# Adjacency tile loads of the three sweeps shared between the SP and ACT DMA queues, with ACT's sweep-1 row loop unrolled

A Trainium2 kernel in raw Bass, reviewed for correctness before it was run.

## The reference

~~~python
import numpy as np
import jax
import jax.numpy as jnp
def _softmax(x, axis=-1):
    return jax.nn.softmax(x, axis=axis)
def _gelu(x):
    return jax.nn.gelu(x, approximate=True)
def _silu(x):
    return jax.nn.silu(x)
def _sigmoid(x):
    return jax.nn.sigmoid(x)
def _layernorm(x, axis=-1, eps=1e-05):
    m = jnp.mean(x, axis=axis, keepdims=True)
    v = jnp.var(x, axis=axis, keepdims=True)
    return (x - m) / jnp.sqrt(v + eps)
def _scatter_add(tgt, idx, src, axis=0):
    return tgt.at[idx].add(src)
def _segment_sum(src, seg, n):
    return jax.ops.segment_sum(src, seg, n)
kernel_name = 'mk_adj_resnorm_d2_adj_r2_eb8da8'
def setup_inputs(seed: int=0):
    np.random.seed(seed)
    _w = jnp.asarray
    def _rec_inputs():
        import jax
        import jax.numpy as jnp
        _gk = jax.random.key(seed)
        x = 0.0001732 + 1 * jax.random.normal(jax.random.fold_in(_gk, 1), (5120, 64), jnp.float32)
        _a = jax.random.bernoulli(jax.random.fold_in(_gk, 2), 0.0015625, (5120, 5120))
        _af = _a.astype(jnp.float32)
        _af = _af * jax.random.uniform(jax.random.fold_in(_gk, 3), (5120, 5120), jnp.float32, 0.05, 0.02)
        adj = _af
        return (x, adj)
    x, adj = _rec_inputs()
    def _L0_gnn_setup():
        import jax, jax.numpy as jnp
        import numpy as np
        N_USERS = 2048
        N_ITEMS = 3072
        EMB = 64
        LN_EPS = 1e-05
        key = jax.random.key(seed)
        ks = jax.random.split(key, 10)
        N = N_USERS + N_ITEMS
        ego = jax.random.normal(ks[0], (N, EMB), jnp.float32)
        adj = (jax.random.uniform(ks[1], (N, N), jnp.float32) < 0.01).astype(jnp.float32) * 0.02
        xav = float(np.sqrt(6.0 / (EMB + EMB)))
        W_u = jax.random.uniform(ks[2], (EMB, EMB), jnp.float32, -xav, xav)
        W_i = jax.random.uniform(ks[3], (EMB, EMB), jnp.float32, -xav, xav)
        diag_u = jax.random.uniform(ks[4], (N_USERS,), jnp.float32, 0.99, 1.01)
        diag_i = jax.random.uniform(ks[5], (N_ITEMS,), jnp.float32, 0.99, 1.01)
        par_u = jax.random.uniform(ks[6], (2,), jnp.float32, 0.0, 0.99)
        par_i = jax.random.uniform(ks[7], (2,), jnp.float32, 0.0, 0.99)
        ln_gamma = jnp.ones((EMB,), jnp.float32)
        ln_beta = jnp.zeros((EMB,), jnp.float32)
        return {'ego_embeddings': ego, 'adj': adj, 'W_u': W_u, 'diag_u': diag_u, 'par_u': par_u, 'W_i': W_i, 'diag_i': diag_i, 'par_i': par_i, 'ln_gamma': ln_gamma, 'ln_beta': ln_beta}
    _L0_gnn_all = _L0_gnn_setup()
    _L0_gnn_in = {k: v for k, v in _L0_gnn_all.items() if k in ('W_u', 'diag_u', 'par_u', 'W_i', 'diag_i', 'par_i', 'ln_gamma', 'ln_beta')}
    del _L0_gnn_all
    def _L1_gnn_setup():
        import jax, jax.numpy as jnp
        import numpy as np
        N, IN_F, OUT_F, K = (8192, 64, 64, 4)
        key = jax.random.key(seed)
        k1, k2, k3 = jax.random.split(key, 3)
        x = jax.random.normal(k1, (N, IN_F), dtype=jnp.float32)
        L_scaled = jax.random.normal(k2, (N, N), dtype=jnp.float32) / np.sqrt(N)
        fan_in, fan_out = (K * IN_F, OUT_F)
        bound = np.sqrt(6.0 / (fan_in + fan_out))
        weight = jax.random.uniform(k3, (K, IN_F, OUT_F), dtype=jnp.float32, minval=-bound, maxval=bound)
        bias = jnp.zeros((OUT_F,), dtype=jnp.float32)
        return {'x': x, 'L_scaled': L_scaled, 'weight': weight, 'bias': bias}
    _L1_gnn_all = _L1_gnn_setup()
    _L1_gnn_in = {k: v for k, v in _L1_gnn_all.items() if k in ('weight', 'bias')}
    del _L1_gnn_all
    return {'x': x, 'adj': adj, 'L0_gnn_W_u': _L0_gnn_in['W_u'], 'L0_gnn_diag_u': _L0_gnn_in['diag_u'], 'L0_gnn_par_u': _L0_gnn_in['par_u'], 'L0_gnn_W_i': _L0_gnn_in['W_i'], 'L0_gnn_diag_i': _L0_gnn_in['diag_i'], 'L0_gnn_par_i': _L0_gnn_in['par_i'], 'L0_gnn_ln_gamma': _L0_gnn_in['ln_gamma'], 'L0_gnn_ln_beta': _L0_gnn_in['ln_beta'], 'L1_gnn_weight': _L1_gnn_in['weight'], 'L1_gnn_bias': _L1_gnn_in['bias']}
def reference(x, adj, L0_gnn_W_u, L0_gnn_diag_u, L0_gnn_par_u, L0_gnn_W_i, L0_gnn_diag_i, L0_gnn_par_i, L0_gnn_ln_gamma, L0_gnn_ln_beta, L1_gnn_weight, L1_gnn_bias):
    import jax
    import jax.numpy as jnp
    def _L0_gnn_ref(ego_embeddings, adj, W_u, diag_u, par_u, W_i, diag_i, par_i, ln_gamma, ln_beta):
        import jax, jax.numpy as jnp
        import numpy as np
        N_USERS = 2048
        N_ITEMS = 3072
        EMB = 64
        LN_EPS = 1e-05
        nu = diag_u.shape[0]
        res = ego_embeddings
        ego_u = ego_embeddings[:nu]
        ego_i = ego_embeddings[nu:]
        u = par_u[0] * par_u[1] * (diag_u[:, None] * ego_u @ W_u) + ego_u
        i = par_i[0] * par_i[1] * (diag_i[:, None] * ego_i @ W_i) + ego_i
        e = jnp.concatenate([u, i], axis=0)
        h = adj @ (adj.T @ e)
        mu = jnp.mean(h, axis=-1, keepdims=True)
        var = jnp.var(h, axis=-1, keepdims=True)
        out = (h - mu) * jax.lax.rsqrt(var + LN_EPS) * ln_gamma + ln_beta + res
        return out
    def _L1_gnn_ref(x, L_scaled, weight, bias):
        import jax, jax.numpy as jnp
        import numpy as np
        N, IN_F, OUT_F, K = (8192, 64, 64, 4)
        Tx_prev2 = x
        Tx_prev1 = L_scaled @ x
        out = Tx_prev2 @ weight[0]
        if K > 1:
            out = out + Tx_prev1 @ weight[1]
        for k in range(2, K):
            Tx_curr = 2.0 * (L_scaled @ Tx_prev1) - Tx_prev2
            out = out + Tx_curr @ weight[k]
            Tx_prev2, Tx_prev1 = (Tx_prev1, Tx_curr)
        return out + bias
    x = _layernorm(x + _L0_gnn_ref(x, adj, L0_gnn_W_u, L0_gnn_diag_u, L0_gnn_par_u, L0_gnn_W_i, L0_gnn_diag_i, L0_gnn_par_i, L0_gnn_ln_gamma, L0_gnn_ln_beta), axis=-1)
    x = _layernorm(x + _L1_gnn_ref(x, adj, L1_gnn_weight, L1_gnn_bias), axis=-1)
    return x
_drawn_inputs = setup_inputs
def setup_inputs(seed=0):
    import zlib
    import numpy as np
    out = dict(_drawn_inputs(seed))
    spreads = {'L0_gnn_ln_gamma': (1.0, 0.2), 'L0_gnn_ln_beta': (0.0, 0.1), 'L1_gnn_bias': (0.0, 0.1)}
    factors = {'L0_gnn_diag_u': 8.0, 'L0_gnn_W_i': 6.213, 'L0_gnn_diag_i': 8.0}
    for name, (base, spread) in spreads.items():
        noise = np.random.default_rng([zlib.crc32(name.encode()), seed]).standard_normal(out[name].shape)
        drawn = base * np.exp(spread * noise) if base else spread * noise
        out[name] = jnp.asarray(drawn.astype(out[name].dtype))
    for name, factor in factors.items():
        out[name] = (out[name] * factor).astype(out[name].dtype)
    return out
~~~

## The kernel before

This version passed the check below.

Parts that the change does not touch are left out, as marked.

~~~python
from contextlib import ExitStack
import concourse.bass as bass
from concourse import mybir
F32 = mybir.dt.float32
BF16 = mybir.dt.bfloat16
ALU = mybir.AluOpType
ACT = mybir.ActivationFunctionType
AX = mybir.AxisListType.X
P = 128
H = 64
PH = 2 * H
Q32 = 32
BANK = 512
PW = 256
PB = PW // P
NQ = P // Q32
EPS = 1e-5
RAW = 4
TURNED = 2
MORE_RAW = 3
MORE_TURNED = 2
AT = 2
DMA = 16
def resnorm_chebyshev(nc, x, adj, W_u, diag_u, par_u, W_i, diag_i, par_i, gamma, beta, weight, bias, out):
    N = adj.shape[0]
    NU = diag_u.shape[0]
    NB = N // P
    NG = N // BANK
    NJ = N // PW
    GB = BANK // P
    NS = NG // 2
    SB = 2 * GB
    UB = NU // P
    assert x.shape[1] == H and N % (2 * BANK) == 0 and NU % P == 0 and NG % 2 == 0 and NJ % 2 == 0
    assert (2 * NG) % RAW == 0 and (2 * NG) % TURNED == 0 and UB % 2 == 0
    with ExitStack() as ctx:
        def sb(name, shape, dt=F32):
            return ctx.enter_context(nc.sbuf_tensor(name, shape, dt))
        def sem(name):
            return ctx.enter_context(nc.semaphore(name))
# ... lines 41 to 93 left out
        banks = [ctx.enter_context(nc.psum_tensor(f"bank{i}", [P, BANK], F32)) for i in range(8)]
# ... lines 95 to 98 left out
        back_bank = banks[5]
        odd_bank = banks[4]
        pt_bank = banks[4]
        o_bank = banks[3]
# ... lines 103 to 136 left out
        w_cleared = sem("w_cleared")
        raw_loaded = [sem(f"raw_loaded{k}") for k in range(RAW + MORE_RAW + 1)]
        tile_turned = sem("tile_turned")
        tile_used = sem("tile_used")
        fold_cleared = sem("fold_cleared")
        odd_copied = sem("odd_copied")
        row_copied = sem("row_copied")
        diag_used = sem("diag_used")
        u_copied = sem("u_copied")
        u_back = sem("u_back")
        u_written = sem("u_written")
        row_kept = sem("row_kept")
        row_back = sem("row_back")
        row_written = sem("row_written")
# ... lines 151 to 160 left out
        SEGS = [NS - 1 - k for k in range(NS)]
        DOWN = [NG - 1 - k for k in range(NG)]
        TILED = NS - 1
        ITEMS = TILED * PB
        T1 = TILED * NG
        assert TILED == RAW and T1 % RAW == 0 and TILED // 2 * GB <= ITEMS and ITEMS % AT == 0
        sweep2 = [(g, c) for g in DOWN for c in range(NG - 1, g, -1)]
        ROWS3 = [g for k in range(NG // 2) for g in (NG - 1 - k, k)]
        sweep3 = [(g, c) for g in ROWS3 for c in range(g, -1, -1)]
        FINISH = 4
        END3 = [sum(g + 1 for g in ROWS3[:i + 1]) for i in range(NG)]
        PAIR = 2 * NG
        first_rows = [(g, DOWN[k + i]) for k in range(0, NG, 2) for g in range(2) for i in range(2)]
        T2 = T1 + NG * NG
        late_tiles = sweep2 + sweep3
        row_end = {n: T1 + ((n + 1) * NG if n else PAIR - 2) for n in range(NG)}
        ROWS1, ROWS2 = NG, 2 * NG - 1
        for n in range(ROWS1, ROWS2 + NG):
            row_end[n] = row_end[n - 1] + (n - ROWS1 + 1 if n < ROWS2 else ROWS3[n - ROWS2] + 1)
        def place1(g, c, n):
            return TURNED + g % 2 if g == c else n % TURNED
        def late_slots(n):
            found = []
            for base, count in ((RAW, RAW + MORE_RAW + 1), (TURNED, TURNED + MORE_TURNED)):
                slot = n % count
                before = T2 // base if slot < base else 0
                last = T2 + n - count if n >= count else (T2 - base + slot if slot < base else None)
                found += [slot, before + n // count, last]
            return found
        def by_chunk(a, width):
            return a.rearrange("p (k f) -> p k f", f=width)
        def wide(a, count):
            return a.rearrange("p (k o) -> p k o", o=1).to_broadcast([P, count, H])
        def quarter(a, g, q):
            return a[BANK * g + P * q:BANK * g + P * (q + 1), :].rearrange("(c j) f -> j c f", j=Q32)
        def chunk_order(a):
            return a.rearrange("p (q c j) -> p c q j", q=NQ, j=Q32)
        def split(a):
            return a.rearrange("p (c q j) -> p c q j", q=NQ, j=Q32)
        block = ctx.enter_context(nc.Block())
        @block.sync
        def _(sp):
            sp.dma_start(diag_rows[0:UB, :], diag_u.rearrange("(b p) -> b p", p=P)).then_inc(consts_loaded, DMA)
            sp.dma_start(diag_rows[UB:NB, :], diag_i.rearrange("(b p) -> b p", p=P)).then_inc(consts_loaded, DMA)
            sp.dma_start(e[:, :, :], x.rearrange("(b p) f -> p b f", p=P)).then_inc(x_loaded, DMA)
            sp.wait_ge(w_cleared, 1)
            for k, a in enumerate((W_u, W_i)):
                for half in range(2):
                    rows_of = slice(H * half, H * (half + 1))
                    sp.dma_start(w_pair[rows_of, k, rows_of], a).then_inc(consts_loaded, DMA)
            for k, a in enumerate((par_u, par_i)):
                sp.dma_start(par[:, 2 * k:2 * k + 2], a.rearrange("(o n) -> o n", o=1).to_broadcast([P, 2]))\
                    .then_inc(consts_loaded, DMA)
            seg_rows = adj.rearrange("(s b p) c -> s p b c", p=P, b=SB)
            block_rows = adj.rearrange("(b i) c -> i b c", i=Q32)
            tile_rows = adj.rearrange("(g b i) c -> g i b c", b=BANK // Q32, i=Q32)
            def load_tile(slot, last, first_block, column):
                if last is not None:
                    sp.wait_ge(tile_turned, last + 1 + RAW)
                for q in (3, 1, 2, 0):
                    sp.dma_start(raw[slot][Q32 * q:Q32 * (q + 1), :].rearrange("p (b c) -> p b c", c=P),
                                 block_rows[:, bass.ds(first_block, BANK // Q32), column + P * q:column + P * (q + 1)])\
                        .then_inc(raw_loaded[slot], DMA)
            def load_layer0_tile(k, last, column):
                if last is not None:
                    sp.wait_ge(tile_turned, last + 1 + RAW)
                for q in range(NQ):
                    sp.dma_start(raw[k][Q32 * q:Q32 * (q + 1), :].rearrange("p (b c) -> p b c", c=P),
                                 tile_rows[2 * SEGS[k] + 1][:, :, bass.ds(column + P * q, P)])\
                        .then_inc(raw_loaded[k], DMA)
            def load_panel(slot, uses, column, tiles=(), first=False):
                for k, s in enumerate(SEGS):
                    if k < TILED:
                        sp.wait_ge(seg_done, (uses * 2 + slot) * TILED + (k + 1))
                    elif not first:
                        sp.wait_ge(low_made, uses * 2 + (slot - 1))
                    sp.dma_start(panels[slot][:, s * SB:(s + 1) * SB, :], seg_rows[s][:, :, bass.ds(column, PW)])\
                        .then_inc(seg_loaded[slot][s], DMA)
                    if tiles and k in (1, 3):
                        load_layer0_tile(*tiles[k // 2])
            load_panel(0, 0, 0, first=True)
            load_panel(1, 0, PW, [(0, None, 0), (1, None, 0)], first=True)
            with sp.Fori(2, NJ // 2 + 1) as pair:
                end = sp.snap(pair * BANK)
                for slot in range(2):
                    load_panel(slot, pair - 1, end + (slot - 2) * PW,
                               [((2 * slot + 2 + n) % RAW, (pair - 1) * TILED + (2 * slot - 2 + n - RAW),
                                 end + (slot - 2) * BANK) for n in range(2)])
            for n in range(2, TILED):
                load_layer0_tile(n, T1 - TILED + n - RAW, (NG - 1) * BANK)
            for n, (g, c) in enumerate(first_rows):
                load_tile(n % RAW, T1 + n - RAW, g * (BANK // Q32), c * BANK)
            with sp.Fori(1, NG // 2) as two:
                for n in range(PAIR):
                    load_tile(n % RAW, two * PAIR + (T1 + n - RAW), (two * 2 + n // NG) * (BANK // Q32),
                              DOWN[n % NG] * BANK)
            for n, (g, c) in enumerate(late_tiles):
                slot, _, last = late_slots(n)[0:3]
                load_tile(slot, last, g * (BANK // Q32), c * BANK)
        @block.gpsimd
        def _(pool):
            nc.gpsimd.memset(ident[:, :], 0.0).then_inc(pool_step, 1)
            nc.gpsimd.memset(both[:, :], 0.0).then_inc(pool_step, 1)
            pool.wait_ge(pool_step, 2)
            nc.gpsimd.affine_select(out=ident[:, :], in_=ident[:, :], compare_op=ALU.not_equal, fill=1.0,
# ... lines 266 to 273 left out
            for k, a in enumerate((gamma, beta, bias)):
                pool.dma_start(rows[:, k, :], a.rearrange("(o f) -> o f", o=1).to_broadcast([P, H]))\
                    .then_inc(late_loaded, DMA)
            for k in range(2):
                pool.dma_start(w[H * k:H * (k + 1), :, :], weight.rearrange("k i o -> i k o"))\
                    .then_inc(late_loaded, DMA)
            for g in range(NG):
                for q in range(NQ):
                    pool.dma_start(xq[Q32 * q:Q32 * (q + 1), g * GB:(g + 1) * GB, :], quarter(x, g, q))\
                        .then_inc(xq_loaded, DMA)
            nc.gpsimd.memset(terms[:, :, H:3 * H], 0.0).then_inc(zeroed, 1)
            pool.wait_ge(late_loaded, DMA * 5)
            pool.wait_ge(xq_loaded, DMA * NG * NQ)
            nc.gpsimd.tensor_tensor(out=xq[:, :, :], in0=xq[:, :, :], in1=xq[:, :, :], op=ALU.add)\
                .then_inc(pool_step, 1)
# ... lines 289 to 291 left out
            for n, g in enumerate(ROWS3):
                pool.wait_ge(out_made, n + 1)
                for q in range(NQ):
                    pool.dma_start(quarter(out, g, q), by_chunk(scratch[Q32 * q:Q32 * (q + 1), 2 + n % 2, 0:GB * H], H))\
                        .then_inc(out_stored[n % 2], DMA)
            for k in range(2):
                pool.wait_ge(out_stored[k], DMA * NQ * (NG // 2))
        @block.vector
        def _(dve):
# ... lines 301 to 305 left out
            roots = [0]
            def remove_mean(a, count):
                mean = stats[:, 0, 0:count]
                chain(nc.vector.tensor_reduce(out=mean, in_=a, axis=AX, op=ALU.add))
                chain(nc.vector.tensor_scalar(mean, mean, 1.0 / H, None, ALU.mult))
                chain(nc.vector.tensor_tensor(a, a, wide(mean, count), ALU.subtract))
            def variance(squares_of, count):
                var = stats[:, 0, 0:count]
                chain(nc.vector.tensor_reduce(out=var, in_=squares_of, axis=AX, op=ALU.add))
                nc.vector.tensor_scalar(var, var, 1.0 / H, EPS, ALU.mult, ALU.add).then_inc(var_made, 1)
            def inverse_root(count):
                inv = stats[:, 2, 0:count]
                roots[0] += 1
                dve.wait_ge(root_made, roots[0])
                chain(nc.vector.reciprocal(inv, stats[:, 1, 0:count]))
                return wide(inv, count)
            dve.sem_inc(tile_turned, RAW)
            nc.vector.memset(w_pair[:, :, :], 0.0).then_inc(w_cleared, 1)
            dve.wait_ge(consts_loaded, DMA * 8)
            chain(nc.vector.tensor_tensor(scales[:, 0:1], par[:, 0:1], par[:, 1:2], ALU.mult))
            chain(nc.vector.tensor_tensor(scales[:, 1:2], par[:, 2:3], par[:, 3:4], ALU.mult))
# ... lines 327 to 329 left out
            chain(nc.vector.tensor_copy(diag[:, :], t_bank[:, 0:NB]))
            dve.wait_ge(x_loaded, DMA)
            for s in SEGS:
                b = slice(s * SB, (s + 1) * SB)
# ... lines 334 to 339 left out
            def turn_tile(slot, loads, place, last):
                dve.wait_ge(raw_loaded[slot], loads)
                if last is not None:
                    dve.wait_ge(tile_used, last + 1 + TURNED)
                nc.vector.transpose(turned[place].rearrange("p (c b i) -> p b c i", c=GB, i=Q32),
                                    raw[slot].rearrange("p (b c i) -> p b c i", c=GB, i=Q32))\
                    .then_inc(tile_turned, 1)
            def turn_low(slot, j, quadrants=range(NQ)):
                if 0 in quadrants:
                    dve.wait_ge(low_used, j)
                low = panels[slot][:, SEGS[-1] * SB:(SEGS[-1] + 1) * SB, :].rearrange("p b (cc c) -> p b cc c", c=P)
                for q in quadrants:
                    for c in range(NQ):
                        last = nc.vector.transpose(
                            low_turned[Q32 * c:Q32 * (c + 1), :, :, Q32 * q:Q32 * (q + 1)],
                            low[Q32 * q:Q32 * (q + 1), :, :, Q32 * c:Q32 * (c + 1)])
                if NQ - 1 in quadrants:
                    last.then_inc(low_made, 1)
# ... lines 358 to 382 left out
            with dve.Fori(0, NG - 1 - NG // 2) as m:
                beside_panel(1, m * 2 + 2, m, 2, m)
                beside_panel(0, m * 2 + 3, None, 4, m)
            dve.wait_ge(late_loaded, DMA * 5)
            dve.wait_ge(ident_made, 2)
            chain(nc.vector.tensor_copy(centre[:, :], ident[:, :]))
# ... lines 389 to 416 left out
            def norm_step(n, step):
# ... lines 418 to 427 left out
                elif step == 3:
                    variance(sq, 2 * GB)
                else:
                    nc.vector.tensor_tensor(terms[:, k, 0:H], y, inverse_root(2 * GB), ALU.mult).then_inc(normed, 1)
            def sweep1_tile(n, g, c):
                t = T1 + n
                if g == c and g >= 2:
                    dve.wait_ge(diag_used, g - 1)
                turn_tile(t % RAW, DMA * NQ * (t // RAW + 1), place1(g, c, n), t - TURNED)
            steps_left = [(n, step) for n in range(NS) for step in range(5)]
            def norm_steps(count):
                for _ in range(count):
                    norm_step(*steps_left.pop(0))
            norm_steps(5)
            sweep1_tile(0, *first_rows[0])
            norm_steps(3)
            sweep1_tile(1, *first_rows[1])
            norm_steps(2)
            for n in range(2, PAIR):
                sweep1_tile(n, *first_rows[n])
                norm_steps(min(len(steps_left), 2 if n == 2 else 1))
            nc.vector.memset(squares[0:H, :], 0.0).then_inc(fold_cleared, 1)
            def write_q(g):
                dve.wait_ge(row_back, g + 1)
                nc.vector.tensor_copy(terms[:, g * GB:(g + 1) * GB, H:2 * H], by_chunk(back_bank[:, :], PH)[:, :, 0:H])\
                    .then_inc(row_written, 1)
            def write_u(g):
                dve.wait_ge(u_back, g + 1)
                k = slice(g * GB, (g + 1) * GB)
                nc.vector.scalar_tensor_tensor(out=terms[:, k, 2 * H:3 * H] if g == NG - 1 else r_start[:, k, :],
                                               in0=by_chunk(back_bank[:, :], PH)[:, :, H:PH], scalar=2.0,
                                               in1=terms[:, k, 0:H], op0=ALU.mult, op1=ALU.subtract)\
# ... lines 460 to 467 left out
            for g in range(2, NG):
                for k, c in enumerate(DOWN):
                    sweep1_tile(g * NG + k, g, c)
                    if g == 2 and k == 0:
# ... lines 472 to 476 left out
            def late_tile(n):
                slot, uses, _, place, _, last = late_slots(n)
                if last is None and place >= TURNED:
                    dve.wait_ge(diag_used, NG - TURNED + 1 + place - TURNED)
                turn_tile(slot, DMA * NQ * (uses + 1), place, last)
            def finish(n):
                y, sq = by_chunk(scratch[:, 2 + n % 2, 0:GB * H], H), by_chunk(squares[:, 0:GB * H], H)
                if n >= 2:
                    dve.wait_ge(out_stored[n % 2], DMA * NQ * (n // 2))
                dve.wait_ge(out_summed, n + 1)
                halves = by_chunk(out_bank[n % 2][:, :], PH)
# ... lines 488 to 493 left out
            n = 0
            for i, g in enumerate(DOWN[1:]):
                for k in range(i + 1):
                    late_tile(n)
                    if n == TURNED - 1:
                        write_q(NG - 1)
                    if n == TURNED:
                        write_u(NG - 1)
                    if i > 0 and k == min(i, 3):
                        write_r(ROWS1 + i - 1, g + 1)
                    n += 1
            for t in range(len(sweep3)):
                late_tile(n)
                n += 1
                if t == 4:
                    write_r(ROWS2 - 1, DOWN[-1])
                if t - FINISH in END3:
                    finish(END3.index(t - FINISH))
            finish(NG - 1)
        @block.scalar
        def _(act):
            for n in range(NS):
                act.wait_ge(x_turned, n + 1)
                if n >= 2:
                    act.wait_ge(e_product, n - 1)
                nc.scalar.copy(scratch[:, n % 2, :], turn_bank[n % 2][:, :]).then_inc(x_copied, 1)
            act.sem_inc(at_copied, 2)
            def copy_turned(i, before):
                act.wait_ge(at_made, before + (i + 1))
                act.wait_ge(at_used, before + (i + 1))
                nc.scalar.copy(at_turned[i % AT], turn_bank[i % 2][:, :]).then_inc(at_copied, 1)
            def keep_t(slot, j):
                act.wait_ge(t_summed, j + 1)
                nc.scalar.copy(t_sum[:, :], t_bank[:, 0:PW]).then_inc(t_copied, 1)
                act.wait_ge(t_combined, j + 1)
                nc.scalar.copy(t_cols[:, slot, :], t_bank[:, PW:PW + PB * H]).then_inc(t_ready, 1)
            def layer0_panel(slot, j):
                for i in range(ITEMS):
                    copy_turned(i, (j - 1) * ITEMS)
                keep_t(slot, j)
            keep_t(0, 0)
            layer0_panel(1, 1)
            with act.Fori(1, NJ // 2) as two:
                layer0_panel(0, two * 2)
                layer0_panel(1, two * 2 + 1)
            def take_h(n, s):
                if n < TILED:
                    act.wait_ge(at_used, AT + (NJ - 1) * ITEMS + (n + 1) * PB)
                    act.wait_ge(tile_used, TURNED + T1 - TILED + n + 1)
                else:
                    act.wait_ge(low_used, NJ + 1)
                nc.scalar.copy(split(scratch[:, n % 2, :]), chunk_order(h_bank[s][:, :])).then_inc(h_copied, 1)
            def take_y(n, s):
                act.wait_ge(h_turned, n + 1)
                nc.scalar.activation(norm_squares[n].rearrange("p (g c f) -> p c g f", g=2, f=H),
                                     h_bank[s][:, :].rearrange("p (c g f) -> p c g f", g=2, f=H), ACT.Square)
                nc.scalar.copy(norm_terms[n].rearrange("p (g c f) -> p c g f", g=2, f=H),
                               t_bank[:, :].rearrange("p (c g f) -> p c g f", g=2, f=H)).then_inc(y_copied, 1)
            def root(n, count):
                act.wait_ge(var_made, n + 1)
                nc.scalar.activation(stats[:, 1, 0:count], stats[:, 0, 0:count], ACT.Sqrt).then_inc(root_made, 1)
            for k, s in enumerate(SEGS):
                for cc in range(PB):
                    if k < TILED:
                        copy_turned(k * PB + cc, (NJ - 1) * ITEMS)
                    if k >= 1:
                        (take_h, take_y)[cc](k - 1, SEGS[k - 1])
                    if (k, cc) == (NS - 1, PB - 1):
                        take_h(k, SEGS[k])
                    if k >= 3:
                        root(2 * k - 6 + cc, 2 * GB)
            take_y(NS - 1, SEGS[-1])
            for n in range(4, 2 * NS):
                root(n, 2 * GB)
            def take_row(n, parity, tiles, kept):
                act.wait_ge(tile_used, TURNED + tiles)
                nc.scalar.copy(split(scratch[:, parity, :]), chunk_order(sum_bank[parity][:, :])).then_inc(row_copied, 1)
                if kept is not None:
                    act.wait_ge(row_copied, n + 1)
                    nc.scalar.copy(kept, scratch[:, parity, :]).then_inc(row_kept, 1)
            def take_q(g, parity, tiles):
                act.wait_ge(tile_used, TURNED + tiles)
                nc.scalar.copy(split(scratch[0:H, parity, :]), chunk_order(sum_bank[parity][0:H, :]))\
                    .then_inc(row_copied, 1)
                act.wait_ge(row_copied, g + 1)
                nc.scalar.copy(sums1[0:H, bass.ds(g * BANK, BANK)], scratch[0:H, parity, :]).then_inc(row_kept, 1)
            def take_u(g, parity):
                act.wait_ge(diag_used, g + 1)
                nc.scalar.copy(split(scratch[H:P, parity, :]), chunk_order(sum_bank[parity][H:P, :]))\
                    .then_inc(u_copied, 1)
                act.wait_ge(u_copied, g + 1)
                nc.scalar.copy(sums1[H:P, bass.ds(g * BANK, BANK)], scratch[H:P, parity, :]).then_inc(row_kept, 1)
            take_q(0, 0, row_end[0])
            take_u(0, 0)
            take_q(1, 1, row_end[1])
            with act.Fori(1, NG // 2) as two:
                for r in range(2):
                    take_u(two * 2 + (r - 1), 1 - r)
                    act.wait_ge(tile_used, (two * 2 + r) * (NG - 1) + (TURNED + T1 + NG))
                    nc.scalar.copy(squares[H:P, :], odd_bank[H:P, :]).then_inc(odd_copied, 1)
                    take_q(two * 2 + r, r, (two * 2 + r + 1) * NG + T1)
            take_u(NG - 1, 1)
            for i, g in enumerate(DOWN[1:]):
                take_row(ROWS1 + i, i % 2, row_end[ROWS1 + i], sums2[:, g * BANK:(g + 1) * BANK])
            def take_p(i):
                act.wait_ge(pt_turned, i + 1)
                nc.scalar.copy(p_turned, pt_bank[0:H, :]).then_inc(pt_copied, 1)
            def take_output(i):
                act.wait_ge(o_summed, 2 * (i + 1))
                nc.scalar.activation(o_turned, o_bank[:, :], ACT.Identity, bias=bias_column[:, :]).then_inc(o_copied, 1)
            for i in range(NG):
                done = [j for j in range(i) if END3[i - 1] <= END3[j] + 2 < END3[i]]
                if i >= 1:
                    take_p(i - 1)
                    take_output(i - 1)
                if i == NG - 1:
                    take_p(i)
                for j in done:
                    root(2 * NS + j, GB)
                take_row(ROWS2 + i, (ROWS2 + i) % 2, row_end[ROWS2 + i], None)
            take_output(NG - 1)
            root(2 * NS + NG - 1, GB)
        @block.tensor
        def _(pe):
            pe.sem_inc(seg_done, 2 * TILED)
            pe.sem_inc(low_used, 1)
            pe.sem_inc(at_used, AT)
            pe.sem_inc(tile_used, TURNED)
            pe.wait_ge(ident_made, 2)
            pe.wait_ge(consts_loaded, DMA * 8)
            nc.tensor.transpose(t_bank[:, 0:NB], diag_rows[:, :], ident[0:NB, 0:NB]).then_inc(diag_turned, 1)
            def turn_x(n, s):
                pe.wait_ge(x_scaled, n + 1)
                if n >= 2:
                    pe.wait_ge(x_copied, n - 1)
                for c in range(SB // 2):
                    b = s * SB + 2 * c
                    last = nc.tensor.transpose(turn_bank[n % 2][:, c * P:(c + 1) * P],
                                               xq[:, b:b + 2, :].rearrange("p k f -> p (k f)"), ident[:, :])
                last.then_inc(x_turned, 1)
            def multiply_x(n, s):
                pe.wait_ge(x_copied, n + 1)
                if n >= 2:
                    pe.wait_ge(e_made, n - 1)
                for c in range(SB // 2):
                    items = int(s * SB + 2 * c >= UB)
                    last = nc.tensor.matmul(banks[n % 2][:, c * PH:(c + 1) * PH], scratch[:, n % 2, c * P:(c + 1) * P],
                                            w_pair[:, items, :], start=True, stop=True)
                last.then_inc(e_product, 1)
            turn_x(0, SEGS[0])
            for n, s in enumerate(SEGS):
                if n + 1 < NS:
                    turn_x(n + 1, SEGS[n + 1])
                multiply_x(n, s)
            def add_t(slot, k, half, half_count, signal=None):
                s = SEGS[k]
                last = None
                for b in range(half * SB // half_count, (half + 1) * SB // half_count):
                    odd = b % 2
                    if last and signal:
                        last.then_inc(signal, 1)
                        signal = None
                    last = nc.tensor.matmul(t_bank[H * odd:H * (odd + 1), 0:PW], e[:, s * SB + b, :],
                                            panels[slot][:, s * SB + b, :], start=(k == 0 and b < 2),
                                            stop=(k == NS - 1 and b >= SB - 2))
                return last
            UNITS = [(k, cc) for k in range(NS) for cc in range(PB)]
# ... lines 661 to 682 left out
            def add_h_tile(k, c, t, stop):
                if c == 0:
                    pe.wait_ge(tile_turned, t + (1 + RAW))
                last = nc.tensor.matmul(h_bank[SEGS[k]][H:P, :], t_quart[:, c * H:(c + 1) * H],
                                        turned[k % TURNED][:, c * BANK:(c + 1) * BANK],
                                        start=False, stop=stop, skip_group_check=True)
                if c == GB - 1:
                    last.then_inc(tile_used, 1)
            def combine_t(j):
                pe.wait_ge(t_copied, j + 1)
# ... lines 693 to 696 left out
            def layer0_panel(slot, j, loads, group=None):
                before = (j - 1) * ITEMS
                def add(u):
# ... lines 700 to 702 left out
                    add_h(1 - slot, *UNITS[u], before, False)
                    if group is not None and u < TILED // 2 * GB:
                        k = slot * (TILED // 2) + u // GB
                        if slot == 0 and u == 0:
                            pe.wait_ge(t_quartered, group + 1)
                        add_h_tile(k, u % GB, group * TILED + k, False)
                for u, (k, cc) in enumerate(UNITS):
# ... lines 710 to 713 left out
                    if cc == 0:
                        pe.wait_ge(seg_loaded[slot][SEGS[k]], loads)
                    last = add_t(slot, k, cc, PB, seg_done if cc == PB - 1 and k < TILED else None)
                    if u == len(UNITS) - 1:
                        last.then_inc(t_summed, 1)
                    if u > 0:
                        add(u - 1)
                add(len(UNITS) - 1)
                combine_t(j)
            for k in range(NS):
                pe.wait_ge(e_made, k + 1)
                pe.wait_ge(seg_loaded[0][SEGS[k]], DMA)
                last = add_t(0, k, 0, 1)
            last.then_inc(t_summed, 1)
# ... lines 728 to 731 left out
            combine_t(0)
            layer0_panel(1, 1, DMA)
            with pe.Fori(0, NJ // 2 - 1) as two:
                layer0_panel(0, two * 2 + 2, (two + 2) * DMA, two)
                layer0_panel(1, two * 2 + 3, (two + 2) * DMA, two)
            def turn_h(n, s):
                pe.wait_ge(h_copied, n + 1)
                if n >= 1:
                    pe.wait_ge(y_copied, n)
                for bank, matrix in ((h_bank[s], centre), (t_bank, centre_gamma)):
                    for c in range(GB):
                        last = nc.tensor.matmul(bank[:, c * P:(c + 1) * P], scratch[:, n % 2, c * P:(c + 1) * P],
                                                matrix[:, :], start=True, stop=True)
                last.then_inc(h_turned, 1)
            pe.wait_ge(weights_made, 6)
            pe.wait_ge(t_ready, NJ)
            before = (NJ - 1) * ITEMS
            for u in range(len(UNITS) + 1):
                if u < ITEMS:
                    turn_blocks(1, *UNITS[u], before)
# ... lines 752 to 762 left out
                if cc == 0 and k >= 1:
                    turn_h(k - 1, SEGS[k - 1])
            def add_tile(t, place, c, parity, first, last_tile, columns, middle=None):
                pe.wait_ge(tile_turned, t + 1 + RAW)
                for i in range(GB):
                    if i == GB // 2 and middle:
                        middle()
                    last = nc.tensor.matmul(sum_bank[parity][:, :], terms[:, c * GB + i, columns],
                                            turned[place][:, i * BANK:(i + 1) * BANK],
                                            start=(first and i == 0), stop=(last_tile and i == GB - 1),
                                            skip_group_check=True)
                last.then_inc(tile_used, 1)
            def add_tile_halves(t, place, c, parity, first, last_tile, middle=None):
                pe.wait_ge(tile_turned, t + 1 + RAW)
                for i in range(GB):
                    if i == GB // 2 and middle:
                        middle()
                    odd = i % 2
                    last = nc.tensor.matmul(sum_bank[parity][H * odd:H * (odd + 1), :],
                                            terms[:, c * GB + i, 2 * H:3 * H],
                                            turned[place][:, i * BANK:(i + 1) * BANK],
                                            start=(first and i < 2), stop=(last_tile and i >= GB - 2))
                last.then_inc(tile_used, 1)
            def turn_row(n, parity, width):
                pe.wait_ge(row_copied, n + 1)
                for c in range(GB):
# ... lines 789 to 797 left out
            def turn_u(g):
# ... lines 799 to 802 left out
                last.then_inc(u_back, 1)
            def add_tile_p(t, place, c, parity, first, middle=None, diag=None):
                pe.wait_ge(tile_turned, t + 1 + RAW)
                for i in range(GB):
                    if i == GB // 2 and middle:
# ... lines 808 to 813 left out
                    if diag is not None:
                        add_diag(diag, i)
                last.then_inc(tile_used, 1)
            def fold(row, parity):
                pe.wait_ge(odd_copied, row - 1)
                pe.wait_ge(fold_cleared, 1)
                nc.tensor.matmul(sum_bank[parity][0:H, :], both[:, :], squares[:, :], start=False, stop=False,
                                 skip_group_check=True)
            def sweep1_row(row, parity, tile):
                pe.wait_ge(u_copied, row - 1)
                nc.tensor.matmul(sum_bank[parity][:, :], zeros[:, 0:P], zeros[:, :], start=True, stop=False,
                                 skip_group_check=True)
                for k, c in enumerate(DOWN):
# ... lines 827 to 832 left out
                    if k == 2:
                        pe.wait_ge(row_written, row)
                        if c < row:
                            for i in range(GB):
# ... lines 837 to 840 left out
                    if c == row - 1:
                        pe.wait_ge(row_written, row)
                    if c == row - 2 and k == 4:
                        middle = lambda: (turn_u(row - 1), fold(row, parity))
# ... lines 845 to 870 left out
            for i, g in enumerate(DOWN[1:]):
                for k, c in enumerate(range(NG - 1, g, -1)):
                    if i == 0:
                        pe.wait_ge(u_written, NG)
                    elif c == g + 1:
                        pe.wait_ge(row_written, ROWS1 + i)
                    middle = (lambda: turn_row(ROWS1 + i - 1, 1 - i % 2, H)) if k == 0 and i > 0 else None
                    add_tile(t, late_slots(t - T2)[3], c, i % 2, k == 0, c == g + 1, slice(H, 3 * H), middle)
# ... lines 879 to 883 left out
            def output_sums(i, g):
                at = slice(g * BANK, (g + 1) * BANK)
                pe.wait_ge(row_kept, 2 * NG + NG - 1)
                if i:
                    pe.wait_ge(o_copied, i)
# ... lines 889 to 891 left out
            def output_row(i):
                pe.wait_ge(row_copied, ROWS2 + i + 1)
                nc.tensor.matmul(o_bank[0:H, :], w_sums3[:, :], scratch[:, (ROWS2 + i) % 2, :], start=False, stop=True)\
                    .then_inc(o_summed, 1)
# ... lines 896 to 907 left out
            for i, g in enumerate(ROWS3):
                for k in range(g + 1):
# ... lines 910 to 918 left out
                    if i == 0 and k == g:
                        pe.wait_ge(row_written, ROWS2)
                    add_tile_halves(t, late_slots(t - T2)[3], g - k, (ROWS2 + i) % 2, k == 0, k == g, middle)
                    t += 1
# ... lines 923 to 931 left out
_INS = ["x", "adj", "L0_gnn_W_u", "L0_gnn_diag_u", "L0_gnn_par_u", "L0_gnn_W_i", "L0_gnn_diag_i", "L0_gnn_par_i",
        "L0_gnn_ln_gamma", "L0_gnn_ln_beta", "L1_gnn_weight", "L1_gnn_bias"]
def kernel(**inputs):
# ... lines 935 to 939 left out
    for name in _INS:
        a = _np.ascontiguousarray(inputs[name])
        arrays[f"in_{name}"] = a
        args.append(nc.dram_tensor(f"in_{name}", a.shape, mybir.dt.from_np(a.dtype), kind="ExternalInput").ap())
    shape = inputs["x"].shape
    args.append(nc.dram_tensor("out_0", shape, F32, kind="ExternalOutput").ap())
# ... lines 946 to 949 left out
~~~

## The change

Each 512×512 adjacency tile of the sweeps arrives as four quadrant DMAs, all issued by SP until now. The change leaves quadrants 1 and 0 on SP and moves 3 and 2 to ACT, so the issue cost is shared by the two hardware queues. ACT issues its half in program order through `load_through(count)`, placed between its PSUM evacuations and square roots. The dynamic row loop on ACT is unrolled so that each load has a static tile index.

~~~diff
--- before.py
+++ after.py
@@ -216,9 +216,9 @@
             tile_rows = adj.rearrange("(g b i) c -> g i b c", b=BANK // Q32, i=Q32)
             def load_tile(slot, last, first_block, column):
                 if last is not None:
                     sp.wait_ge(tile_turned, last + 1 + RAW)
-                for q in (3, 1, 2, 0):
+                for q in (1, 0):
                     sp.dma_start(raw[slot][Q32 * q:Q32 * (q + 1), :].rearrange("p (b c) -> p b c", c=P),
                                  block_rows[:, bass.ds(first_block, BANK // Q32), column + P * q:column + P * (q + 1)])\
                         .then_inc(raw_loaded[slot], DMA)
             def load_layer0_tile(k, last, column):
@@ -551,8 +551,29 @@
                                t_bank[:, :].rearrange("p (c g f) -> p c g f", g=2, f=H)).then_inc(y_copied, 1)
             def root(n, count):
                 act.wait_ge(var_made, n + 1)
                 nc.scalar.activation(stats[:, 1, 0:count], stats[:, 0, 0:count], ACT.Sqrt).then_inc(root_made, 1)
+            block_rows = adj.rearrange("(b i) c -> i b c", i=Q32)
+            issued = [0]
+            def load_upper(slot, last, g, c):
+                act.wait_ge(tile_turned, last + 1 + RAW)
+                for q in (3, 2):
+                    act.dma_start(raw[slot][Q32 * q:Q32 * (q + 1), :].rearrange("p (b c) -> p b c", c=P),
+                                  block_rows[:, g * (BANK // Q32):(g + 1) * (BANK // Q32),
+                                             c * BANK + P * q:c * BANK + P * (q + 1)])\
+                        .then_inc(raw_loaded[slot], DMA)
+            def load_through(count):
+                for n in range(issued[0], min(count, NG * NG + len(late_tiles))):
+                    if n < NG * NG:
+                        g, c = first_rows[n] if n < PAIR else (n // NG, DOWN[n % NG])
+                        load_upper(n % RAW, T1 + n - RAW, g, c)
+                    else:
+                        slot, _, last = late_slots(n - NG * NG)[0:3]
+                        if last is None:
+                            last = T2 - 1
+                        load_upper(slot, last, *late_tiles[n - NG * NG])
+                issued[0] = max(issued[0], count)
+            load_through(2)
             for k, s in enumerate(SEGS):
                 for cc in range(PB):
                     if k < TILED:
                         copy_turned(k * PB + cc, (NJ - 1) * ITEMS)
@@ -561,57 +582,64 @@
                     if (k, cc) == (NS - 1, PB - 1):
                         take_h(k, SEGS[k])
                     if k >= 3:
                         root(2 * k - 6 + cc, 2 * GB)
+            load_through(4)
             take_y(NS - 1, SEGS[-1])
             for n in range(4, 2 * NS):
                 root(n, 2 * GB)
-            def take_row(n, parity, tiles, kept):
-                act.wait_ge(tile_used, TURNED + tiles)
+            def take_row(n, parity, kept):
+                load_through(row_end[n] - T1 + RAW + MORE_RAW)
+                act.wait_ge(tile_used, TURNED + row_end[n])
                 nc.scalar.copy(split(scratch[:, parity, :]), chunk_order(sum_bank[parity][:, :])).then_inc(row_copied, 1)
                 if kept is not None:
                     act.wait_ge(row_copied, n + 1)
                     nc.scalar.copy(kept, scratch[:, parity, :]).then_inc(row_kept, 1)
-            def take_q(g, parity, tiles):
-                act.wait_ge(tile_used, TURNED + tiles)
+            def take_q(g, parity):
+                load_through(row_end[g] - T1 + RAW)
+                act.wait_ge(tile_used, TURNED + row_end[g])
                 nc.scalar.copy(split(scratch[0:H, parity, :]), chunk_order(sum_bank[parity][0:H, :]))\
                     .then_inc(row_copied, 1)
                 act.wait_ge(row_copied, g + 1)
-                nc.scalar.copy(sums1[0:H, bass.ds(g * BANK, BANK)], scratch[0:H, parity, :]).then_inc(row_kept, 1)
+                nc.scalar.copy(sums1[0:H, g * BANK:(g + 1) * BANK], scratch[0:H, parity, :]).then_inc(row_kept, 1)
             def take_u(g, parity):
                 act.wait_ge(diag_used, g + 1)
                 nc.scalar.copy(split(scratch[H:P, parity, :]), chunk_order(sum_bank[parity][H:P, :]))\
                     .then_inc(u_copied, 1)
                 act.wait_ge(u_copied, g + 1)
-                nc.scalar.copy(sums1[H:P, bass.ds(g * BANK, BANK)], scratch[H:P, parity, :]).then_inc(row_kept, 1)
-            take_q(0, 0, row_end[0])
+                nc.scalar.copy(sums1[H:P, g * BANK:(g + 1) * BANK], scratch[H:P, parity, :]).then_inc(row_kept, 1)
+            take_q(0, 0)
             take_u(0, 0)
-            take_q(1, 1, row_end[1])
-            with act.Fori(1, NG // 2) as two:
-                for r in range(2):
-                    take_u(two * 2 + (r - 1), 1 - r)
-                    act.wait_ge(tile_used, (two * 2 + r) * (NG - 1) + (TURNED + T1 + NG))
-                    nc.scalar.copy(squares[H:P, :], odd_bank[H:P, :]).then_inc(odd_copied, 1)
-                    take_q(two * 2 + r, r, (two * 2 + r + 1) * NG + T1)
+            take_q(1, 1)
+            for row in range(2, NG):
+                load_through(row * NG + 2 + RAW)
+                take_u(row - 1, 1 - row % 2)
+                load_through(row * NG + NG - row + RAW)
+                act.wait_ge(tile_used, row * (NG - 1) + (TURNED + T1 + NG))
+                nc.scalar.copy(squares[H:P, :], odd_bank[H:P, :]).then_inc(odd_copied, 1)
+                take_q(row, row % 2)
             take_u(NG - 1, 1)
             for i, g in enumerate(DOWN[1:]):
-                take_row(ROWS1 + i, i % 2, row_end[ROWS1 + i], sums2[:, g * BANK:(g + 1) * BANK])
+                take_row(ROWS1 + i, i % 2, sums2[:, g * BANK:(g + 1) * BANK])
             def take_p(i):
                 act.wait_ge(pt_turned, i + 1)
                 nc.scalar.copy(p_turned, pt_bank[0:H, :]).then_inc(pt_copied, 1)
             def take_output(i):
                 act.wait_ge(o_summed, 2 * (i + 1))
                 nc.scalar.activation(o_turned, o_bank[:, :], ACT.Identity, bias=bias_column[:, :]).then_inc(o_copied, 1)
+            START3 = NG * NG + len(sweep2)
             for i in range(NG):
                 done = [j for j in range(i) if END3[i - 1] <= END3[j] + 2 < END3[i]]
                 if i >= 1:
+                    load_through(START3 + END3[i - 1] + RAW + MORE_RAW + 1)
                     take_p(i - 1)
                     take_output(i - 1)
                 if i == NG - 1:
                     take_p(i)
                 for j in done:
+                    load_through(START3 + END3[j] + FINISH + RAW + MORE_RAW + 1)
                     root(2 * NS + j, GB)
-                take_row(ROWS2 + i, (ROWS2 + i) % 2, row_end[ROWS2 + i], None)
+                take_row(ROWS2 + i, (ROWS2 + i) % 2, None)
             take_output(NG - 1)
             root(2 * NS + NG - 1, GB)
         @block.tensor
         def _(pe):
~~~

## The check

The check is the build for the chip, then a run in the instruction-level simulator with its race detector on. The run must end, and the outputs must be finite and agree with the reference within bounds. The ways it can end:

A. it passes
B. a data race: two accesses to the same memory (SBUF, PSUM or DRAM) that nothing orders, a PSUM bank conflict among them
C. a semaphore race: a wait that different increments can meet, or an increment or clear that is not ordered with a wait and can change what the wait sees
D. deadlock or hang: instructions wait on each other for ever, whether the build finds the cycle, the simulator stops, or the run times out
E. NaN or inf turns up in an output or on the way
F. wrong values: finite, but they differ from the reference by more than the check allows
G. a read of memory that was never written or still holds another tile's data, or an access out of bounds
H. the build refuses the kernel: no space, an operand or instruction that the hardware rules do not allow, or a check of the builder such as low-precision accumulation
I. the chip stops the program with an error

## The review, before the run

Constants: NG=10, NS=5, T1=40, PAIR=20, T2=140, RAW=4, PB=2.

**Semaphore `raw_loaded[slot]`.** Each sweep tile still adds 64: SP gives 2×16 and ACT gives 2×16. DVE waits for the full `DMA * NQ * (t // RAW + 1)`. Neither queue can start the slot's next tile before `tile_turned` passes `last + 1 + RAW`, and that turn needed all 64. No partial mix of increments can satisfy a wait, so this is safe.

**Raw buffers.** ACT waits on the same `tile_turned` value as SP, so the transpose's read is ordered before the overwrite. For late slots 4 to 7, SP has no explicit wait, but its n=3 load already waited for tile T2-1. ACT's `last = T2 - 1` gives the same order. The two queues write disjoint partitions.

**Unrolled row loop.** `take_u(row - 1, 1 - row % 2)`, the `tile_used` threshold and `row_end[row]` = T1+(row+1)·NG match the old expressions. Shapes and access patterns match SP's. Arithmetic is unchanged.

**ACT program order against DVE.** ACT now feeds DVE, so an ACT wait placed before a load must not depend on that load. This deserves the least trust.

- `load_through(2)` issues tiles 0 and 1. It needs layer-0 tiles 36 and 37 turned. Their places are freed by tiles 34 and 35, which PE uses in panel 19, before the `t_combined` that `keep_t` already awaited. The DVE lines for these turns are left out, but the dependency looks satisfiable.
- The `SEGS` loop runs `root(0)` to `root(3)`. DVE makes the fourth variance after `sweep1_tile(1)`, whose load is already issued. This is safe.
- `load_through(4)` issues tiles 2 and 3 and no more. Their slots are free, since the `take_h` waits already covered tile 39.
- Next come `take_y` and `for n in range(4, 2 * NS): root(n, 2 * GB)`, with no load between them. The next loads are in `take_q(0, 0)`, whose `load_through` argument is 18+4 = 22.

On DVE, ten norm steps (segments 0 and 1) are done by the time the `range(2, PAIR)` loop starts:

- n=2: `sweep1_tile(2)`, then segment 2 steps 0 and 1.
- n=3: `sweep1_tile(3)`, then segment 2 step 2.
- n=4: `sweep1_tile(4)`, then segment 2 step 3, which is `variance(sq, 2 * GB)`.

Each segment makes two variances. ACT takes 2·NS roots for five segments, and step 3 holds the second. Before `sweep1_tile(4)`, `var_made` is therefore at most 2+2+1 = 5.

`root(5)` waits for `var_made >= 6`, so ACT stops there.

`sweep1_tile(4)` is t=44, slot 0, and waits for `raw_loaded[0] >= 64*12 = 768`. Ten layer-0 tiles give 640 and tile 40 gives 64. SP's half of tile 44 gives 32, for a total of 736. The missing 32 belong to ACT's quadrants 3 and 2 of tile 4, which sit behind `root(5)` in ACT's stream.

SP cannot make up the count, because its next slot-0 load waits for tile 44 to be turned. ACT waits for DVE and DVE waits for ACT. PE, SP and Pool then run dry behind them.

Before the change SP issued all four quadrants independently of ACT's roots, so this cycle did not exist. Later code guards the same pattern: in sweep 3, `load_through(START3 + END3[j] + FINISH + RAW + MORE_RAW + 1)` precedes each `root` inside the `done` loop. The sweep-1 root loop has no such call. Tiles up to index 14 must be issued before `root(9)` can be satisfied.

The remaining `load_through` counts in sweeps 1 to 3 are only partly checkable with PE lines left out. They come after the stuck point.

Chances: A 4%, B 1%, C 2%, D 90%, E 0.5%, F 1%, G 0.5%, H 1%, I 0%.

Forecast: D

## The result

The version deadlocked.

~~~text
DeadlockException: Deadlock detected!
simulate(): machine quiescent with 45 timeline(s) still parked — deadlock:
  core 0 I-1482: parked on SemWait { wait: SyncWait { sync_type: semaphore, id: 143, ant_name: Some("raw_loaded0"), wait_mode: sem_ge_imm, wait_value: Some(768), wait_reg: None }, receive_overhead_ns: 11 }
  core 0 I-2562: parked on SemWait { wait: SyncWait { sync_type: semaphore, id: 140, ant_name: Some("var_made"), wait_mode: sem_ge_imm, wait_value: Some(6), wait_reg: None }, receive_overhead_ns: 8 }
  core 0 I-2564: parked on DeviceAcquire { device: Engine { engine: Activation, component: WAIT_STAGE }, role: OTHER, parts: DeviceParts { mask: 65535, mode: 0 } }
  core 0 I-2566: parked on DeviceAcquire { device: Engine { engine: Activation, component: WAIT_STAGE }, role: OTHER, parts: DeviceParts { mask: 65535, mode: 0 } }
  core 0 I-2568: parked on DeviceAcquire { device: Engine { engine: Activation, component: WAIT_STAGE }, role: OTHER, parts: DeviceParts { mask: 65535, mode: 0 } }
  core 0 I-2570: parked on DeviceAcquire { device: Engine { engine: Activation, component: WAIT_STAGE }, role: OTHER, parts: DeviceParts { mask: 65535, mode: 0 } }
  core 0 I-2572: parked on DeviceAcquire { device: Engine { engine: Activation, component: WAIT_STAGE }, role: OTHER, parts: DeviceParts { mask: 65535, mode: 0 } }
  core 0 I-312: parked on SemWait { wait: SyncWait { sync_type: semaphore, id: 151, ant_name: Some("tile_turned"), wait_mode: sem_ge_imm, wait_value: Some(49), wait_reg: None }, receive_overhead_ns: 0 }
  core 0 I-4080: parked on DeviceAcquire { device: Engine { engine: PE, component: WAIT_STAGE }, role: OTHER, parts: DeviceParts { mask: 65535, mode: 0 } }
  core 0 I-4080: parked on SemWait { wait: SyncWait { sync_type: semaphore, id: 151, ant_name: Some("tile_turned"), wait_mode: sem_ge_imm, wait_value: Some(49), wait_reg: None }, receive_overhead_ns: 29 }
  core 0 I-4081: parked on DeviceAcquire { device: Engine { engine: PE, component: WAIT_STAGE }, role: OTHER, parts: DeviceParts { mask: 65535, mode: 0 } }
  core 0 I-4082: parked on DeviceAcquire { device: Engine { engine: PE, component: WAIT_STAGE }, role: OTHER, parts: DeviceParts { mask: 65535, mode: 0 } }
  core 0 I-4083: parked on DeviceAcquire { device: Engine { engine: PE, component: WAIT_STAGE }, role: OTHER, parts: DeviceParts { mask: 65535, mode: 0 } }
  core 0 I-4085: parked on DeviceAcquire { device: Engine { engine: PE, component: WAIT_STAGE }, role: OTHER, parts: DeviceParts { mask: 65535, mode: 0 } }
[cut]
~~~

## The repair

A later version passed the same check. Against the failing version:

~~~diff
--- before.py
+++ after.py
@@ -580,18 +580,19 @@
                     if k >= 1:
                         (take_h, take_y)[cc](k - 1, SEGS[k - 1])
                     if (k, cc) == (NS - 1, PB - 1):
                         take_h(k, SEGS[k])
                     if k >= 3:
                         root(2 * k - 6 + cc, 2 * GB)
             load_through(4)
             take_y(NS - 1, SEGS[-1])
             for n in range(4, 2 * NS):
+                load_through(max(4, n // 2 * 5 + n % 2 * 3 - 8))
                 root(n, 2 * GB)
             def take_row(n, parity, kept):
                 load_through(row_end[n] - T1 + RAW + MORE_RAW)
                 act.wait_ge(tile_used, TURNED + row_end[n])
                 nc.scalar.copy(split(scratch[:, parity, :]), chunk_order(sum_bank[parity][:, :])).then_inc(row_copied, 1)
                 if kept is not None:
                     act.wait_ge(row_copied, n + 1)
                     nc.scalar.copy(kept, scratch[:, parity, :]).then_inc(row_kept, 1)
             def take_q(g, parity):
~~~

## Why

**The fault.** ACT's half of each sweep tile sits in ACT's program order. The first-sweep square-root loop was left with no loads inside it:

`load_through(4)`, then `take_y(NS - 1, SEGS[-1])`, then `for n in range(4, 2 * NS): root(n, 2 * GB)`.

The next load call is in `take_q(0, 0)`, after the whole loop. There `load_through(row_end[g] - T1 + RAW)` asks for 58 - 40 + 4 = 22 tiles. Sweep tiles 4 and up therefore get their upper quadrants only after `root(9)`.

**Order on DVE.** Each trip of `for n in range(2, PAIR):` calls `sweep1_tile` first and `norm_steps` second. Ten steps (segments 0 and 1, four variances) are done before the loop. Trips 2 and 3 do steps 0 to 2 of segment 2, which brings `var_made` to 5. Trip 4 turns sweep tile 4 and only then runs step 3, `variance(sq, 2 * GB)`, the sixth increment.

**The cycle.** In DVE's code, the wait for tile 4 comes before the sixth variance. In ACT's code, `root(5)` comes before the load of tile 4.

- ACT waits in `root(5)` for `var_made` to reach 6, which DVE raises after turning tile 4.
- DVE waits for `raw_loaded0` to reach 768. Tile 4 is t = 44, in slot 0, so the wait is 64 × (44 // 4 + 1) = 768.

The count stops at 736: ten layer-0 tiles give 640, tile 40 gives 64, and SP's two quadrants of tile 44 give 32. The missing 32 are ACT's.

The tool prints both of these waits, `Some("raw_loaded0")` at `Some(768)` and `Some("var_made")` at `Some(6)`. PE's wait for `tile_turned` at 49 is 44 + 1 + RAW, so PE wants the same tile. I-312 has the same value, which fits SP's load of tile n = 8 (`last` = 44). The tool does not print that instruction's engine. PE's and I-312's waits follow from the cycle and do not cause it.

**The repair.** One line is added, inside the loop and before each root: `load_through(max(4, n // 2 * 5 + n % 2 * 3 - 8))`. It gives 4, 5, 7, 10, 12 and 15 for n = 4 to 9. DVE's schedule needs these counts:

| root | variance comes after sweep tile | tiles that must be issued |
|---|---|---|
| 5 | 4 (segment 2, step 3) | 5 |
| 6 | 6 (segment 3, step 0) | 7 |
| 7 | 9 (segment 3, step 3) | 10 |
| 8 | 11 (segment 4, step 0) | 12 |
| 9 | 14 (segment 4, step 3) | 15 |

For n = 4 the call does nothing, since four tiles are already issued.

The new waits inside `load_upper` close no other cycle. Tile 4 needs tile 40 turned, tile 9 needs tile 45 and tile 14 needs tile 50. DVE reaches each of those turns with the loads and roots that ACT has already issued.

This is a cure. It moves the DMAs ahead of the wait that depends on them and relaxes no wait. No other line changed, so the later `load_through` placements, the unrolled row loop and the split of quadrants between SP and ACT needed no correction to pass this check.

**Not settled.** The lines that place the first variance in a segment are left out. Step 0 is inferred from the repair, whose counts for n = 6 and n = 8 would be too small for a later step. The cycle at `root(5)` does not depend on this, because step 3 is printed. A repair of only the n = 5 trip should stop again at `root(6)`; not run.

## On a chip

It should hang on a chip too, ending in a timeout: by the code, each side's increment stands behind the other side's wait in its own instruction stream, and no timing supplies the missing 32. The Trainium skill, "Debugging Trainium Hangs", lists an unsatisfiable set of semaphore waits as a cause of kernel hangs; no chip run is shown.

## The review in hindsight

The review was right, and the tool's two main waits match its numbers. The deciding step was taking ACT's stream in order and asking, at each wait, which loads were still behind it: "Next come `take_y` and `for n in range(4, 2 * NS): root(n, 2 * GB)`, with no load between them."

It then walked DVE's loop trip by trip, found `var_made` at most 5 before `sweep1_tile(4)`, and counted `raw_loaded[0]` to 736 against 768. It also closed the escape, since SP's next slot-0 load waits for tile 44 to be turned.

Its remark that tiles up to index 14 must be issued before `root(9)` agrees with the repair's last count of 15. The comparison with the guarded `done` loop in sweep 3 was a useful sign of a missing call. No real flaw decided anything.

## What to carry to other kernels

When DMA issue moves from an engine that only loads to one that also computes, each load gains a dependency on every wait before it in that engine's stream. For each such wait, find the producer's matching increment, list the tiles the producer consumes before it, and check that all of them are issued before the wait. Do this for every trip of the loop: here roots 5 to 9 each needed a different count. Matching totals of increments and waits do not show this, because the missing increment does exist in the code, only too late.
